# A change to a kernel

A Trainium2 kernel in raw Bass. Each change is traced through the code before it is run; then its result is given, and at the end why.

## The inputs

From the reference program:

~~~python
kernel_name = 'mk_sandwich_d1_jaxref_r4_68d77b'
~~~

The reference program's inputs, by name, type and shape:

~~~text
L0_attn_x: float32 [2, 4096, 256]
L0_attn_W_in: float32 [256, 1024]
L0_attn_conv_w: float32 [512, 1, 4]
L0_attn_conv_b: float32 [512]
L0_attn_W_xproj: float32 [512, 48]
L0_attn_W_dt: float32 [16, 512]
L0_attn_b_dt: float32 [512]
L0_attn_A_log: float32 [512, 16]
L0_attn_D_skip: float32 [512]
L0_attn_W_out: float32 [512, 256]
L0_ffn_router: float32 [256, 8]
L0_ffn_experts_gate: float32 [8, 256, 128]
L0_ffn_experts_up: float32 [8, 256, 128]
L0_ffn_experts_down: float32 [8, 128, 256]
L0_ffn_shared_gate: float32 [256, 256]
L0_ffn_shared_up: float32 [256, 256]
L0_ffn_shared_down: float32 [256, 256]
~~~

## The kernel

This version passes the check below. Parts that the changes do not touch are left out, as marked.

~~~python
from contextlib import ExitStack
import concourse.bass as bass
from concourse import mybir
class Stage:
    def __init__(self, sem, per):
        self.sem, self.per = sem, per
    def at(self, chunk, k=None):
        value = chunk * self.per + (self.per if k is None else k)
        return max(value, 0)
def mamba_moe_kernel(nc, x, w_in, conv_w, conv_b, w_xproj, w_dt, b_dt, a_log, d_skip, w_out,
                     router, e_gate, e_up, e_down, s_gate, s_up, s_down, out):
    f32 = mybir.dt.float32
    ALU, ACT, X = mybir.AluOpType, mybir.ActivationFunctionType, mybir.AxisListType.X
    P = 128
    BATCH, LENGTH, DM = x.shape
    DI, TAPS = conv_w.shape[0], conv_w.shape[2]
    NS = a_log.shape[1]
    RANK = w_dt.shape[0]
    E = router.shape[1]
    T = 512
    NT = T // P
    KM = DM // P
    J = DI // P
    SH = s_gate.shape[1] // P
    F = SH + E
    CHUNKS = BATCH * LENGTH // T
    EPS = 1e-5
    ROW_B, ROW_DT, ROW_C, ROW_K = 0, 32, 64, 96
    XD_ROWS = ROW_C + NS
    HTS = 2
    DAS = 2
    HS = 3
    with ExitStack() as ctx:
        def sb(name, shape, dt=f32):
            return ctx.enter_context(nc.sbuf_tensor(name, shape, dt))
        def ps(name):
            return ctx.enter_context(nc.psum_tensor(name, [P, 512], f32))
        def stage(name, per):
            return Stage(ctx.enter_context(nc.semaphore(name)), per)
        WIN = sb("w_in_sb", [P, KM, 2 * DI])
        WG = sb("w_gate_sb", [P, KM, F, P])
        WU = sb("w_up_sb", [P, KM, F, P])
        WD = sb("w_down_sb", [P, F, DM])
        WO = sb("w_out_sb", [P, J, DM])
        WX = sb("w_xproj_sb", [P, J, XD_ROWS])
        WDT = sb("w_dt_sb", [P, DI])
        WR = sb("router_sb", [P, KM, E])
        CW = sb("conv_w_sb", [P, J, TAPS])
        CB_ = sb("conv_b_sb", [P, J])
        BDT = sb("b_dt_sb", [P, J])
        DSK = sb("d_skip_sb", [P, J])
        ANEG = sb("a_neg", [P, J, NS])
        EPS4, HALF4, ONE = sb("eps", [P, NT]), sb("minus_half", [P, NT]), sb("one", [P, 1])
        MINUS4 = sb("minus_one", [P, NT])
        VE = {w: sb(f"var_eps_{w}", [P, NT]) for w in ("xa", "o", "x1", "y")}
        IDN = sb("ident", [P, P])
        RANKS = sb("ranks", [P, E])
        XA = sb("xa", [P, NT, DM])
        ZB = sb("z_buf", [P, J, T])
        XN = ZB[:, 0:2, :].rearrange("p j t -> p (j t)").rearrange("p (a d) -> p a d", a=NT)
        XT = ZB[:, 2:4, :]
        HALO = sb("halo", [P, BATCH, J, TAPS - 1])
        HEAD = sb("head", [P, J, TAPS - 1])
        HEAD1, HEAD2 = sb("head1", [P, J, 2]), sb("head2", [P, J, 1])
        U = sb("u", [P, 2, J, T])
        YD = sb("y_d", [P, J, T])
        SZ = sb("silu_z", [P, 2, J, T])
        DL = sb("delta", [P, 2, J, T])
        DU = sb("delta_u", [P, J, T])
        XD = sb("x_dbl", [P, 2, T])
        CT = sb("c_t", [P, 2, NT, NS])
        BB = sb("b_rows", [P, 2, T])
        BU = sb("d_bu", [P, 4, 2, T])
        H = sb("h", [P, HS, J, T])
        CARRY = sb("carry", [P, BATCH, NS, J])
        YT = sb("y_t", [P, NT, DI])
        XR = sb("xr", [P, NT, DM])
        X1T = sb("x1_t", [P, KM, T])
        TG = sb("silu_gate", [P, 2, T])
        HF = sb("hidden", [P, 2, T])
        UP = sb("up", [P, 2, T])
        CB = sb("coef_rows", [P, 2, T])
        ST = {w: sb(f"stats_{w}", [P, NT, 6]) for w in ("xa", "o")}
        ST["x1"] = ST["y"] = ST["o"]
        MV = {w: sb(f"mean_var_{w}", [P, NT, 2]) for w in ("xa", "o", "x1", "y")}
        RS = {w: sb(f"rstd_{w}", [P, NT]) for w in ("xa", "o", "x1", "y")}
        MR = {w: sb(f"mean_rstd_{w}", [P, NT]) for w in ("xa", "o", "x1", "y")}
        R_SMALL = sb("r_small", [P, 4, NT])
        RMAX, RSUM, RINV, R1 = (R_SMALL[:, i, :] for i in range(4))
        RM = sb("r_mask", [P, NT, E])
        COEF = sb("coef", [P, NT, E])
        B_ROWS = nc.dram_tensor("b_rows_hbm", [2, NS, T], f32).ap()
        K_ROWS = nc.dram_tensor("coef_rows_hbm", [2, E, T], f32).ap()
        HT = [ps(f"ht{i}") for i in range(HTS)]
        DN = [ps("dn0"), ps("dn1")]
        RP, RQ, RL = (DN[0][:, 64 + 32 * i:64 + 32 * i + NT * E].rearrange("p (a e) -> p a e", a=NT)
                      for i in range(3))
        DA = [ps(f"d_a{i}") for i in range(DAS)]
        RING = [ps("ring0"), ps("ring1")]
        const_ld, xa_ld = stage("const_ld", 0), stage("xa_ld", 16)
        xr_ld, out_st = stage("xr_ld", 16), stage("out_st", 16)
        bb_ld = [stage(f"bb{i}_ld", 16 * NS // 2) for i in range(2)]
        cb_ld = [stage(f"cb{i}_ld", 16 * E // 2) for i in range(2)]
        b_out, k_out = stage("b_out", 16), stage("k_out", 16)
        zeroed, ident_made, consts = stage("zeroed", 0), stage("ident_made", 0), stage("consts", 0)
        a_exp, ffn_ld = stage("a_exp", 0), stage("ffn_ld", 0)
        ht_full = stage("ht_full", NT * NS)
        full = {w: stage(f"{w}_full", n) for w, n in dict(
            yd=J, xt=KM, xin=J, z=J, x1t=KM, gt=F, up=F, cf=1, xd=1, ct=1, dl=J).items()}
        o_full, rt_full = stage("o_full", NT), stage("rt_full", 1)
        down = stage("down", F)
        ex = stage("ex", NS * J)
        yd, y_first, xt = stage("yd", J), stage("y_first", NT), stage("xt", KM)
        rstd = {w: stage(f"rstd_{w}_s", 2) for w in ("xa", "o", "x1", "y")}
        softplus = stage("softplus", J)
        halo = stage("halo_s", J)
        x1t, tg, up = stage("x1t_s", KM), stage("tg_s", F), stage("up_s", F)
        rex, cff = stage("rex", 1), stage("cff", 1)
        xd, ct = stage("xd_s", 1), stage("ct_s", 1)
        tap0, scaled = stage("tap0", J), stage("scaled", TAPS - 1)
        shift = {w: stage(f"shift_{w}", n) for w, n in dict(xa=2, o=1, x1=2, y=3).items()}
        stream = stage("stream", NT)
        scan, add_c, carry = stage("scan", NS * J), stage("add_c", (NS - 1) * NT), stage("carry_s", NS)
        stats = {w: stage(f"stats_{w}_s", 2 * NT) for w in ("xa", "o", "x1", "y")}
        norm = {w: stage(f"norm_{w}", NT) for w in ("xa", "x1")}
        resid = {w: stage(f"resid_{w}", NT) for w in ("o", "y")}
        y_gate = stage("y_gate", J)
        conv, conv_last = stage("conv", (J - 1) * TAPS), stage("conv_last", TAPS)
        u_s, sz = stage("u_s", J), stage("sz", J)
        RT_STEPS = 18
        rt = stage("rt", RT_STEPS)
        bu = stage("bu", 2 * NS)
        hf = stage("hf", SH + 2 * E)
        du = stage("du", J)
        head = stage("head_s", 6)
        def hf_done(k):
            return k + 1 if k < SH else SH + 2 * (k + 1 - SH)
        def up_used(k):
            return k + 1 if k < SH else hf_done(k) - 1
        SLOTS = NS * NT
        XIN_PE, TAP0_ACT, CONV = (5, 5, 8, 9), (5, 6, 9, 9), (7, 8, 11, 11)
        POOL_J, POOL_CONV = J - 1, 11
        YD_PE, YD_DVE, Y_GATE, OUT_PE = 3, 4, 5, (6, 6, 7, 7)
        O_STATS, X1_STATS, X1T_PE = 9, 10, 11
        PAIR_AT = (12, 21, 31, 41, 50)
        ROUTER_PE, ROUTE_DVE, ROUTE_EXP = 14, (15, 17, 18), 15
        XD_PE, CF_PE, CT_PE = 18, 20, 47
        DL_PE, DL_ACT = (27, 28, 37, 38), (29, 29, 39, 39)
        XA_STATS, XA_RSTD, XA_NORM = (31, 31, 41, 41), 43, 49
        DU_POOL = (58, 58, 60, 60)
        Z_PE, Y_STATS = (56, 57, 60, 61), 60
        SILU = {8: [("u", 0), ("u", 1)], 12: [("u", 2), ("u", 3)], 58: [("z", 0), ("z", 1)], 62: [("z", 2), ("z", 3)]}
        LATER = {13: 16, 22: 25, 28: 31, 32: 35, 42: 45, 51: 54}
        ADDS, todo = {}, iter(range(NT, SLOTS))
        for t in range(2 * NT + 1, SLOTS):
            count = 0 if t in LATER else 2 if t in LATER.values() else 1
            ADDS[t] = [next(todo) for _ in range(count)]
        def yd_bank(j):
            return RING[j] if j < 2 else DN[j - 2]
        def added(c, q):
            if q < NT:
                return y_first.sem, y_first.at(c, q + 1)
            return add_c.sem, add_c.at(c, q - NT + 1)
        def gate_slot(f):
            return PAIR_AT[f // 2] + f % 2
        def silu_slot(f):
            return PAIR_AT[f // 2] + 2
        def up_slot(f):
            return gate_slot(f) + 3
        def hf_slot(f):
            return gate_slot(f) + 5
        def down_slot(f):
            if f // 2 + 1 < len(PAIR_AT):
                return PAIR_AT[f // 2 + 1] + (2, 5)[f % 2]
            return gate_slot(f) + 8
        MIDDLE = ([("xd", 1, 0, 0), ("cf", -1, 0, 1)], [("dl", 1, 0, 0), ("dl", 1, 1, 1)],
                  [("dl", 1, 2, 0), ("dl", 1, 3, 1)], [("ct", 1, 0, 0)], [])
        RING_USE = [("xt", 1, 0, 0), ("xt", 1, 1, 1)]
# ... lines 179 to 185 left out
        def ring_place(what, k):
            return next(i for i, use in enumerate(RING_USE) if use[0] == what and use[2] == k)
        def ring_bank(what, k):
            return RING[RING_USE[ring_place(what, k)][3]]
# ... lines 190 to 203 left out
        def run(body):
            for s in range(-2, CHUNKS + 2):
                body(s, s, s % 2)
        def parts(lo):
            return exists(lo), exists(lo - 1), exists(lo + 1)
        def exists(chunk):
            return 0 <= chunk < CHUNKS
        def tokens(dram, batch, index):
            return dram[batch, bass.ds(index * T, T), :].rearrange("(a p) d -> p a d", p=P)
        block = ctx.enter_context(nc.Block())
        @block.sync
        def _(sp):
# ... lines 216 to 234 left out
            ffn_loads.append((WD[:, SH:F, :], e_down.rearrange("e p c -> p e c")))
            sp.dma_start(XA[:, :, :], tokens(x, 0, 0)).then_inc(xa_ld.sem, 16)
            with nc.allow_non_contiguous_dma(reason="512 values each"):
                for dst, src in loads:
# ... lines 239 to 248 left out
            def b_store(c, r):
                sp.wait_ge(xd.sem, xd.at(c))
                sp.dma_start(B_ROWS[r, :, :], XD[ROW_B:ROW_B + NS, r, :]).then_inc(b_out.sem, 16)
            def b_row(c, r, n):
                if n < 2:
                    if n == 0:
                        sp.wait_ge(b_out.sem, b_out.at(c))
                    sp.wait_ge(bu.sem, bu.at(c - 1, 2 * (n + NS - 2) + 2))
                else:
                    sp.wait_ge(bu.sem, bu.at(c, 2 * (n - 2) + 2))
                sp.dma_start(BB[:, n % 2, :], over_partitions(B_ROWS[r, n:n + 1, :]))\
                  .then_inc(bb_ld[n % 2].sem, 16)
            def coef_row(c, rc, e):
# ... lines 262 to 267 left out
                sp.dma_start(CB[:, e % 2, :], over_partitions(K_ROWS[rc, e:e + 1, :]))\
                  .then_inc(cb_ld[e % 2].sem, 16)
            def over_partitions(row):
                return row.unsqueeze(1).to_broadcast([1, P, T])
            def body(s, lo, r, half):
                with_scan, ffn, prep = parts(lo)
                for t in range(SLOTS):
# ... lines 275 to 280 left out
                    if lo + 2 > 0 and exists(lo + 2) and t == 2:
                        following, transposed = tokens(x, r, half + 1), full["xt"].at(s + 1)
                        sp.wait_ge(full["xt"].sem, transposed)
                        sp.dma_start(XA[:, :, :], following).then_inc(xa_ld.sem, 16)
                    if exists(lo - 2) and t == 3:
                        result, added = tokens(out, r, half - 1), stream.at(s - 2)
# ... lines 287 to 303 left out
        IDENT_MADE = 2 + E
        CONST_LOADS, FFN_LOADS = (7 + 3) * 16, (2 + 4 * KM + 2) * 16
        @block.tensor
        def _(pe):
# ... lines 308 to 324 left out
            def x_t(s, lo):
                pe.wait_ge(norm["xa"].sem, norm["xa"].at(s + 1))
                for k in range(KM):
                    pe.wait_ge(*ring_user_before(s, lo, "xt", k))
                    for a in range(NT):
                        last = nc.tensor.transpose(ring_bank("xt", k)[:, a * P:(a + 1) * P],
                                                   XA[:, a, k * P:(k + 1) * P], IDN[:, :])
                    last.then_inc(full["xt"].sem, 1)
            def x_in(s, lo, j):
                if j == 0:
                    pe.wait_ge(xt.sem, xt.at(s + 1))
                pe.wait_ge(*ring_user_before(s, lo, "xin", j))
                for k in range(KM):
                    last = nc.tensor.matmul(ring_bank("xin", j)[:, :], WIN[:, k, j * P:(j + 1) * P],
                                            XT[:, k, :], start=(k == 0), stop=(k == KM - 1))
                last.then_inc(full["xin"].sem, 1)
# ... lines 341 to 350 left out
            def transpose_y(s, lo, j):
                pe.wait_ge(*added(s - 1, SLOTS - 1))
                if j < 2:
                    pe.wait_ge(*ring_user_before(s, lo, "yd", j))
# ... lines 355 to 373 left out
            def ffn_part(s, lo, t):
                c = s - 1
                if t == YD_PE:
                    for j in range(J):
                        transpose_y(s, lo, j)
                for j in range(J):
                    if t == OUT_PE[j]:
                        project_out(c, j)
                if t == X1T_PE:
                    for a in range(NT):
                        pe.wait_ge(norm["x1"].sem, norm["x1"].at(c, a + 1))
                        for k in range(KM):
                            last = nc.tensor.transpose(DN[k][:, a * P:(a + 1) * P],
                                                       XN[:, a, k * P:(k + 1) * P], IDN[:, :])
                            if a == NT - 1:
                                last.then_inc(full["x1t"].sem, 1)
                if t == ROUTER_PE:
                    pe.wait_ge(x1t.sem, x1t.at(c))
                    for a in range(NT):
                        for k in range(KM):
                            last = nc.tensor.matmul(DN[0][:, a * E:(a + 1) * E],
                                                    X1T[:, k, a * P:(a + 1) * P], WR[:, k, :],
                                                    start=(k == 0), stop=(k == KM - 1))
                    last.then_inc(rt_full.sem, 1)
                for f in range(F):
                    if t == gate_slot(f):
                        if f == 0:
                            pe.wait_ge(x1t.sem, x1t.at(c))
                        pe.wait_ge(*ring_user_before(s, lo, "gt", f))
                        bank = ring_bank("gt", f)
                        for k in range(KM):
                            last = nc.tensor.matmul(bank[:, :], WG[:, k, f, :], X1T[:, k, :],
                                                    start=(k == 0), stop=(k == KM - 1))
                        last.then_inc(full["gt"].sem, 1)
                    if t == up_slot(f):
                        pe.wait_ge(*ring_user_before(s, lo, "up", f))
                        bank = ring_bank("up", f)
                        for k in range(KM):
                            last = nc.tensor.matmul(bank[:, :], WU[:, k, f, :], X1T[:, k, :],
                                                    start=(k == 0), stop=(k == KM - 1))
                        last.then_inc(full["up"].sem, 1)
                    if t == down_slot(f):
                        down_part(c, f)
                if t == CF_PE:
                    pe.wait_ge(rt.sem, rt.at(c))
                    pe.wait_ge(*ring_user_before(s, lo, "cf", 0))
                    bank = ring_bank("cf", 0)
                    for a in range(NT):
                        last = nc.tensor.matmul(bank[0:E, a * P:(a + 1) * P], COEF[:, a, :],
                                                IDN[:, :], start=True, stop=True)
                    last.then_inc(full["cf"].sem, 1)
# ... lines 425 to 434 left out
            def prep_part(s, lo, o, t):
                c = s + 1
                if t == 0:
                    x_t(s, lo)
                for j in range(J):
                    if t == XIN_PE[j]:
                        x_in(s, lo, j)
                for j in range(J):
                    if t == Z_PE[j]:
                        pe.wait_ge(*ring_user_before(s, lo, "z", j))
                        for k in range(KM):
                            last = nc.tensor.matmul(ring_bank("z", j)[:, :], WIN[:, k, DI + j * P:DI + (j + 1) * P],
                                                    XT[:, k, :], start=(k == 0), stop=(k == KM - 1))
                        last.then_inc(full["z"].sem, 1)
                if t == XD_PE:
                    pe.wait_ge(*ring_user_before(s, lo, "xd", 0))
                    for j in range(J):
                        pe.wait_ge(u_s.sem, u_s.at(c, j + 1))
                        last = nc.tensor.matmul(ring_bank("xd", 0)[0:XD_ROWS, :], WX[:, j, :], U[:, o, j, :],
                                                start=(j == 0), stop=(j == J - 1))
                    last.then_inc(full["xd"].sem, 1)
                for j in range(J):
                    if t == DL_PE[j]:
                        if j == 0:
                            pe.wait_ge(xd.sem, xd.at(c))
                        pe.wait_ge(*ring_user_before(s, lo, "dl", j))
                        nc.tensor.matmul(ring_bank("dl", j)[:, :],
                                         WDT[ROW_DT:ROW_DT + RANK, j * P:(j + 1) * P],
                                         XD[ROW_DT:ROW_DT + RANK, o, :], start=True, stop=True)\
                          .then_inc(full["dl"].sem, 1)
                if t == CT_PE:
                    pe.wait_ge(xd.sem, xd.at(c))
                    pe.wait_ge(*ring_user_before(s, lo, "ct", 0))
                    for a in range(NT):
                        last = nc.tensor.matmul(ring_bank("ct", 0)[:, a * NS:(a + 1) * NS],
                                                XD[ROW_C:ROW_C + NS, o, a * P:(a + 1) * P],
                                                IDN[ROW_C:ROW_C + NS, ROW_C:ROW_C + NS],
                                                start=True, stop=True)
                    last.then_inc(full["ct"].sem, 1)
            run(body)
        @block.scalar
        def _(act):
# ... lines 477 to 488 left out
                                     scale=ANEG[:, j, n:n + 1]).then_inc(ex.sem, 1)
            def first_state(s, r, a):
                act.wait_ge(ht_full.sem, ht_full.at(s, a + 1))
                act.wait_ge(ct.sem, ct.at(s))
                act.wait_ge(full["yd"].sem, full["yd"].at(s - 1))
                nc.scalar.activation(YT[:, a, :], HT[a % HTS][:, :], ACT.Copy, scale=CT[:, r, a, 0:1])\
                  .then_inc(y_first.sem, 1)
            def normed(w, c, dst, src):
                act.wait_ge(shift[w].sem, shift[w].at(c))
                if w == "x1":
                    act.wait_ge(resid["o"].sem, resid["o"].at(c))
                for a in range(NT):
                    nc.scalar.activation(dst[:, a, :], src[:, a, :], ACT.Identity,
                                         bias=MR[w][:, a:a + 1], scale=RS[w][:, a:a + 1])\
                      .then_inc(norm[w].sem, 1)
            def shift_result(c):
                act.wait_ge(shift["y"].sem, shift["y"].at(c))
                for a in range(NT):
                    act.wait_ge(resid["y"].sem, resid["y"].at(c, a + 1))
                    nc.scalar.activation(XR[:, a, :], XR[:, a, :], ACT.Identity,
                                         bias=MR["y"][:, a:a + 1]).then_inc(stream.sem, 1)
            def body(s, lo, r):
                with_scan, ffn, prep = parts(lo)
                o = 1 - r
                for t in range(SLOTS):
                    ahead = t + DAS
                    if with_scan and ahead < SLOTS:
                        decay(s, r, ahead)
                    if prep and ahead >= SLOTS:
                        decay(s + 1, o, ahead - SLOTS)
                    if with_scan and NT < t <= 2 * NT:
                        first_state(s, r, t - NT - 1)
                    if exists(lo - 2) and t == 3:
                        shift_result(s - 2)
                    if ffn:
                        ffn_part(s, lo, o, t)
                    if prep:
                        prep_part(s, lo, o, t)
                    if exists(lo + 2) and t == XA_NORM:
                        normed("xa", s + 2, XA, XA)
            def ffn_part(s, lo, o, t):
                c = s - 1
                if t == X1_STATS:
                    normed("x1", c, XN, XR)
                if t == X1T_PE:
                    for k in range(KM):
                        act.wait_ge(full["x1t"].sem, full["x1t"].at(c, k + 1))
                        act.wait_ge(full["up"].sem, full["up"].at(c - 1))
                        nc.scalar.activation(X1T[:, k, :], DN[k][:, :], ACT.Copy)\
                          .then_inc(x1t.sem, 1)
                if t == ROUTE_EXP:
                    act.wait_ge(rt.sem, rt.at(c, 2))
                    nc.scalar.activation(RP[:, :, :], RP[:, :, :], ACT.Exp).then_inc(rex.sem, 1)
                for f in range(F):
                    if t == silu_slot(f):
                        act.wait_ge(full["gt"].sem, full["gt"].at(c, f + 1))
                        act.wait_ge(hf.sem, hf.at(c, up_used(f - 2)) if f >= 2 else hf.at(c - 1, up_used(F + f - 2)))
                        nc.scalar.activation(TG[:, f % 2, :], ring_bank("gt", f)[:, :], ACT.Silu)\
                          .then_inc(tg.sem, 1)
                    if t == up_slot(f) + 1:
                        act.wait_ge(full["up"].sem, full["up"].at(c, f + 1))
                        nc.scalar.activation(UP[:, f % 2, :], ring_bank("up", f)[:, :], ACT.Copy)\
                          .then_inc(up.sem, 1)
                if t == CF_PE + 1:
                    act.wait_ge(full["cf"].sem, full["cf"].at(c))
                    nc.scalar.activation(XD[ROW_K:ROW_K + E, o, :], ring_bank("cf", 0)[0:E, :],
                                         ACT.Copy).then_inc(cff.sem, 1)
            def prep_part(s, lo, o, t):
                c = s + 1
                if t == 1:
                    for k in range(KM):
                        act.wait_ge(full["xt"].sem, full["xt"].at(c, k + 1))
                        nc.scalar.activation(XT[:, k, :], ring_bank("xt", k)[:, :], ACT.Copy)\
                          .then_inc(xt.sem, 1)
                for j in range(J):
                    if t == TAP0_ACT[j]:
                        act.wait_ge(full["xin"].sem, full["xin"].at(c, j + 1))
                        act.wait_ge(head.sem, head.at(c))
                        nc.scalar.activation(HALO[:, o, j, :], ring_bank("xin", j)[:, T - TAPS + 1:], ACT.Copy)\
                          .then_inc(halo.sem, 1)
                        act.wait_ge(yd.sem, yd.at(c - 2))
                        act.wait_ge(du.sem, du.at(c - 2))
                        nc.scalar.activation(U[:, o, j, TAPS - 1:], ring_bank("xin", j)[:, TAPS - 1:], ACT.Identity,
                                             bias=CB_[:, j:j + 1], scale=CW[:, j, TAPS - 1:])\
                          .then_inc(tap0.sem, 1)
                        if j == POOL_J:
                            act.wait_ge(o_full.sem, o_full.at(c - 2))
                            act.wait_ge(conv_last.sem, conv_last.at(c - 1))
                            for k in range(TAPS - 1):
                                back = TAPS - 1 - k
                                nc.scalar.activation(YD[:, k, back:], ring_bank("xin", j)[:, 0:T - back], ACT.Copy,
                                                     scale=CW[:, j, k:k + 1]).then_inc(scaled.sem, 1)
                for what, k in SILU.get(t, ()):
                    if what == "u":
                        if k == POOL_J:
                            act.wait_ge(conv_last.sem, conv_last.at(c))
                        else:
                            act.wait_ge(conv.sem, conv.at(c, TAPS * (k + 1)))
                        nc.scalar.activation(U[:, o, k, :], U[:, o, k, :], ACT.Silu).then_inc(u_s.sem, 1)
                    else:
                        act.wait_ge(full["z"].sem, full["z"].at(c, k + 1))
                        act.wait_ge(y_gate.sem, y_gate.at(s - 1))
                        nc.scalar.activation(SZ[:, o, k, :], ring_bank("z", k)[:, :], ACT.Silu).then_inc(sz.sem, 1)
                if t == XD_PE + 1:
                    act.wait_ge(full["xd"].sem, full["xd"].at(c))
                    act.wait_ge(b_out.sem, b_out.at(c - 2))
                    nc.scalar.activation(XD[0:XD_ROWS, o, :], ring_bank("xd", 0)[0:XD_ROWS, :], ACT.Copy)\
                      .then_inc(xd.sem, 1)
                for j in range(J):
                    if t == DL_ACT[j]:
                        act.wait_ge(full["dl"].sem, full["dl"].at(c, j + 1))
                        act.wait_ge(du.sem, du.at(c - 2))
                        nc.scalar.activation(DL[:, o, j, :], ring_bank("dl", j)[:, :], ACT.Softplus,
                                             bias=BDT[:, j:j + 1]).then_inc(softplus.sem, 1)
                if t == CT_PE + 1:
                    act.wait_ge(full["ct"].sem, full["ct"].at(c))
                    act.wait_ge(add_c.sem, add_c.at(c - 2))
                    nc.scalar.activation(CT[:, o, :, :].rearrange("p a n -> p (a n)"),
                                         ring_bank("ct", 0)[:, 0:NT * NS], ACT.Copy).then_inc(ct.sem, 1)
            run(body)
        @block.vector
        def _(dve):
            nc.vector.memset(WX[:, :, :], 0.0)
            nc.vector.memset(HALO[:, :, :, :], 0.0)
            nc.vector.memset(CARRY[:, :, :, :], 0.0)
            nc.vector.memset(ONE[:, :], 1.0)
            nc.vector.memset(HALF4[:, :], -0.5)
            nc.vector.memset(MINUS4[:, :], -1.0)
            nc.vector.memset(EPS4[:, :], EPS).then_inc(zeroed.sem, 1)
            dve.wait_ge(const_ld.sem, CONST_LOADS)
            dve.wait_ge(ident_made.sem, IDENT_MADE)
            dve.wait_ge(a_exp.sem, 1)
            nc.vector.tensor_scalar(ANEG[:, :, :], ANEG[:, :, :], -1.0, None, ALU.mult).then_inc(consts.sem, 1)
            dve.wait_ge(consts.sem, 1)
            def scan_step(s, r, n, j):
                dve.wait_ge(ex.sem, ex.at(s, n * J + j + 1))
                if j % 2 == 0:
                    dve.wait_ge(bu.sem, bu.at(s, 2 * n + j // 2 + 1))
                if j == 0:
                    dve.wait_ge(ht_full.sem, ht_full.at(s, NT * (n - HS + 1)))
                    dve.wait_ge(carry.sem, carry.at(s, n - HS + 1))
                nc.vector.tensor_tensor_scan(H[:, (NS * s + n) % HS, j, :], DA[(n * J + j) % DAS][:, :],
                                             BU[:, (2 * n + j // 2) % 4, j % 2, :],
                                             CARRY[:, r, n, j:j + 1], ALU.mult, ALU.add)\
                  .then_inc(scan.sem, 1)
            def add_state(c, r, q):
                n, a = q // NT, q % NT
                dve.wait_ge(ht_full.sem, ht_full.at(c, q + 1))
                dve.wait_ge(*added(c, q - NT))
                nc.vector.scalar_tensor_tensor(YT[:, a, :], HT[q % HTS][:, :], CT[:, r, a, n:n + 1],
                                               YT[:, a, :], ALU.mult, ALU.add).then_inc(add_c.sem, 1)
            def skip_u(c, o, j, prepared):
                dve.wait_ge(conv_last.sem, conv_last.at(prepared))
                dve.wait_ge(full["yd"].sem, full["yd"].at(c, j + 1))
                dve.wait_ge(o_full.sem, o_full.at(c - 1))
                nc.vector.scalar_tensor_tensor(YD[:, j, :], U[:, o, j, :], DSK[:, j:j + 1], yd_bank(j)[:, :],
                                               ALU.mult, ALU.add).then_inc(yd.sem, 1)
            def moments(w, c, a, tile):
                nc.vector.bn_stats(ST[w][:, a, :], tile).then_inc(stats[w].sem, 1)
            def moments_end(w, c):
                dve.wait_ge(stats[w].sem, stats[w].at(c, NT))
                dve.wait_ge(shift[w].sem, shift[w].at(c - 1))
                for a in range(NT):
                    nc.vector.bn_aggr(MV[w][:, a, :], ST[w][:, a, :]).then_inc(stats[w].sem, 1)
            def add_stream_o(c, a):
                dve.wait_ge(xr_ld.sem, xr_ld.at(c))
                dve.wait_ge(rstd["o"].sem, rstd["o"].at(c))
                nc.vector.scalar_tensor_tensor(XR[:, a, :], dn(a), RS["o"][:, a:a + 1], XR[:, a, :],
                                               ALU.mult, ALU.add).then_inc(resid["o"].sem, 1)
            def add_stream_y(c, a):
                dve.wait_ge(rstd["y"].sem, rstd["y"].at(c))
                nc.vector.scalar_tensor_tensor(XR[:, a, :], dn(a), RS["y"][:, a:a + 1], XR[:, a, :],
                                               ALU.mult, ALU.add).then_inc(resid["y"].sem, 1)
            def dn(a):
                return DN[a // 2][:, (a % 2) * DM:(a % 2 + 1) * DM]
            def body(s, lo, r):
                with_scan, ffn, prep = parts(lo)
                o = 1 - r
                for t in range(SLOTS):
                    if with_scan:
                        scan_step(s, r, t // J, t % J)
                    if ffn:
                        ffn_part(s - 1, o, t, s if with_scan else s - 1)
                    if prep:
                        conv_part(s + 1, o, t)
                    if with_scan and t in ADDS:
                        for q in ADDS[t]:
                            add_state(s, r, q)
                    for a in range(NT):
                        if exists(lo + 2) and t == XA_STATS[a]:
                            dve.wait_ge(xa_ld.sem, xa_ld.at(s + 2))
                            moments("xa", s + 2, a, XA[:, a, :])
                            if a == NT - 1:
                                moments_end("xa", s + 2)
                    if ffn and t == 0:
                        add_state(s - 1, o, SLOTS - NT - 1)
                    if exists(lo - 2) and t == 0:
                        for a in range(NT):
                            add_stream_y(s - 2, a)
                    if ffn and t in (1, 2):
                        for a in (2 * t - 2, 2 * t - 1):
                            add_state(s - 1, o, SLOTS - NT + a)
            def over(t):
                return t.unsqueeze(2).to_broadcast([P, NT, E])
            def route(c, i):
                if i == 2:
                    dve.wait_ge(rex.sem, rex.at(c))
                elif i > 0:
                    dve.wait_ge(rt.sem, rt.at(c, i))
                logits = DN[0][:, 0:NT * E].rearrange("p (a e) -> p a e", a=NT)
                if i == 0:
                    dve.wait_ge(rt_full.sem, rt_full.at(c))
                    last = nc.vector.tensor_reduce(RMAX, logits, X, ALU.max)
                elif i == 1:
                    last = nc.vector.tensor_tensor(RP[:, :, :], logits, over(RMAX), ALU.subtract)
                elif i == 2:
                    last = nc.vector.tensor_reduce(RSUM, RP[:, :, :], X, ALU.add)
                elif i == 3:
                    last = nc.vector.reciprocal(RINV, RSUM)
                elif i == 4:
                    last = nc.vector.tensor_tensor(RP[:, :, :], RP[:, :, :], over(RINV), ALU.mult)
                elif i in (5, 11):
                    src = RP if i == 5 else RL
                    last = nc.vector.tensor_reduce(R1, src[:, :, :], X, ALU.max)
                elif i in (6, 12):
                    src = RP if i == 6 else RL
                    last = nc.vector.tensor_tensor(RQ[:, :, :], src[:, :, :], over(R1), ALU.is_equal)
                elif i in (7, 13):
                    last = nc.vector.tensor_tensor(RQ[:, :, :], RQ[:, :, :], RANKS[:, :].unsqueeze(1).to_broadcast([P, NT, E]), ALU.mult)
                elif i in (8, 14):
                    last = nc.vector.tensor_reduce(R1, RQ[:, :, :], X, ALU.max)
                elif i in (9, 15):
                    dst = RM if i == 9 else RQ
                    last = nc.vector.tensor_tensor(dst[:, :, :], RQ[:, :, :], over(R1), ALU.is_equal)
                elif i == 10:
                    last = nc.vector.scalar_tensor_tensor(RL[:, :, :], RM[:, :, :], -4.0, RP[:, :, :],
                                                          ALU.mult, ALU.add)
                elif i == 16:
                    last = nc.vector.tensor_tensor(RM[:, :, :], RM[:, :, :], RQ[:, :, :], ALU.add)
                else:
                    last = nc.vector.tensor_tensor(COEF[:, :, :], RM[:, :, :], RP[:, :, :], ALU.mult)
                last.then_inc(rt.sem, 1)
            def ffn_part(c, o, t, prepared):
                if t == YD_DVE:
                    for j in range(J):
                        skip_u(c, o, j, prepared)
                if t == O_STATS:
                    for a in range(NT):
                        dve.wait_ge(o_full.sem, o_full.at(c, 2 * (a // 2) + 2))
                        moments("o", c, a, dn(a))
                    moments_end("o", c)
                if t == X1_STATS:
                    for a in range(NT):
                        add_stream_o(c, a)
                    for a in range(NT):
                        dve.wait_ge(resid["o"].sem, resid["o"].at(c, a + 1))
                        moments("x1", c, a, XR[:, a, :])
                    moments_end("x1", c)
                if t == ROUTE_DVE[0]:
                    route(c, 0)
                    route(c, 1)
                for half in range(2):
                    if t == ROUTE_DVE[1 + half]:
                        for i in range(8):
                            route(c, 8 * half + 2 + i)
                if t == Y_STATS:
                    dve.wait_ge(down.sem, down.at(c))
                    for a in range(NT):
                        moments("y", c, a, dn(a))
                    moments_end("y", c)
            def conv_head(c, o, j, done):
                dve.wait_ge(tap0.sem, tap0.at(c, j + 1))
                dve.wait_ge(head.sem, head.at(c))
                nc.vector.scalar_tensor_tensor(U[:, o, j, 0:TAPS - 1], ring_bank("xin", j)[:, 0:TAPS - 1],
                                               CW[:, j, TAPS - 1:], HEAD[:, j, :],
                                               ALU.mult, ALU.add).then_inc(done.sem, 1)
            def conv_part(c, o, t):
                if t == CONV[POOL_J]:
                    dve.wait_ge(scaled.sem, scaled.at(c))
                    conv_head(c, o, POOL_J, conv_last)
                for j in range(POOL_J):
                    if t == CONV[j]:
                        conv_head(c, o, j, conv)
                        for i in range(TAPS - 1):
                            k = TAPS - 2 - i
                            back = TAPS - 1 - k
                            dve.wait_ge(conv.sem, conv.at(c, TAPS * j + i + 1))
                            nc.vector.scalar_tensor_tensor(U[:, o, j, back:], ring_bank("xin", j)[:, 0:T - back],
                                                           CW[:, j, k:k + 1], U[:, o, j, back:],
                                                           ALU.mult, ALU.add).then_inc(conv.sem, 1)
            run(body)
        @block.gpsimd
        def _(pool):
            nc.gpsimd.memset(IDN[:, :], 0.0).then_inc(ident_made.sem, 1)
            pool.wait_ge(ident_made.sem, 1)
            nc.gpsimd.affine_select(out=IDN[:, :], in_=IDN[:, :], compare_op=ALU.not_equal, fill=1.0,
                                    base=0, pattern=[[-1, P]], channel_multiplier=1)\
              .then_inc(ident_made.sem, 1)
            for e in range(E):
                nc.gpsimd.memset(RANKS[:, e:e + 1], float(E - e)).then_inc(ident_made.sem, 1)
            pool.wait_ge(zeroed.sem, 1)
            pool.wait_ge(consts.sem, 1)
            def before_chunk(c, o):
                def taps(k, width):
                    return CW[:, :, k:k + 1].to_broadcast([P, J, width])
                pool.wait_ge(halo.sem, halo.at(c - 2))
                pool.wait_ge(conv.sem, conv.at(c - 1))
                pool.wait_ge(conv_last.sem, conv_last.at(c - 1))
                nc.gpsimd.tensor_tensor(HEAD[:, :, :], HALO[:, o, :, :], taps(0, 3), ALU.mult).then_inc(head.sem, 1)
                nc.gpsimd.tensor_tensor(HEAD1[:, :, :], HALO[:, o, :, 1:], taps(1, 2), ALU.mult)\
                  .then_inc(head.sem, 1)
                nc.gpsimd.tensor_tensor(HEAD2[:, :, :], HALO[:, o, :, 2:], taps(2, 1), ALU.mult)\
                  .then_inc(head.sem, 1)
                pool.wait_ge(head.sem, head.at(c, 3))
                nc.gpsimd.tensor_tensor(HEAD[:, :, 0:2], HEAD[:, :, 0:2], HEAD1[:, :, :], ALU.add)\
                  .then_inc(head.sem, 1)
                pool.wait_ge(head.sem, head.at(c, 4))
                nc.gpsimd.tensor_tensor(HEAD[:, :, 0:1], HEAD[:, :, 0:1], HEAD2[:, :, :], ALU.add)\
                  .then_inc(head.sem, 1)
                pool.wait_ge(head.sem, head.at(c, 5))
                nc.gpsimd.tensor_tensor(HEAD[:, :, :], HEAD[:, :, :],
                                        CB_[:, :].unsqueeze(2).to_broadcast([P, J, TAPS - 1]), ALU.add)\
                  .then_inc(head.sem, 1)
            def rstd_of(w, c):
                used = (norm if w in norm else resid)[w]
                pool.wait_ge(stats[w].sem, stats[w].at(c))
                pool.wait_ge(used.sem, used.at(c - 1))
                nc.gpsimd.tensor_tensor(VE[w][:, :], MV[w][:, :, 1], EPS4[:, :], ALU.add)\
                  .then_inc(rstd[w].sem, 1)
                pool.wait_ge(rstd[w].sem, rstd[w].at(c, 1))
                nc.gpsimd.tensor_tensor(RS[w][:, :], VE[w][:, :], HALF4[:, :], ALU.pow)\
                  .then_inc(rstd[w].sem, 1)
                if w == "y":
                    pool.wait_ge(stream.sem, stream.at(c - 1))
                pool.wait_ge(rstd[w].sem, rstd[w].at(c))
                if w == "o":
                    pool.wait_ge(shift["y"].sem, shift["y"].at(c - 1))
                nc.gpsimd.tensor_tensor(MR[w][:, :], MV[w][:, :, 0], RS[w][:, :], ALU.mult)\
                  .then_inc(shift[w].sem, 1)
                if w == "y":
                    pool.wait_ge(shift["y"].sem, shift["y"].at(c, 1))
                    pool.wait_ge(shift["o"].sem, shift["o"].at(c))
                    nc.gpsimd.tensor_tensor(MR["y"][:, :], MR["y"][:, :], MR["o"][:, :], ALU.add)\
                      .then_inc(shift["y"].sem, 1)
                if w != "o":
                    pool.wait_ge(shift[w].sem, shift[w].at(c, 2 if w == "y" else 1))
                    nc.gpsimd.tensor_tensor(MR[w][:, :], MR[w][:, :], MINUS4[:, :], ALU.mult)\
                      .then_inc(shift[w].sem, 1)
            def inflow(s, n, h):
                pool.wait_ge(bb_ld[n % 2].sem, bb_ld[n % 2].at(s, 16 * (n // 2 + 1)))
                if n == 0:
                    pool.wait_ge(du.sem, du.at(s, 2 * h + 2))
                if n < 2:
                    pool.wait_ge(scan.sem, scan.at(s - 1, (n + NS - 2) * J + 2 * h + 2))
                else:
                    pool.wait_ge(scan.sem, scan.at(s, (n - 2) * J + 2 * h + 2))
                nc.gpsimd.tensor_tensor(BU[:, (2 * n + h) % 4, :, :], DU[:, 2 * h:2 * h + 2, :],
                                        BB[:, n % 2, :].unsqueeze(1).to_broadcast([P, 2, T]),
                                        ALU.mult).then_inc(bu.sem, 1)
            def body(s, lo, r):
                with_scan, ffn, prep = parts(lo)
                o = 1 - r
                for t in range(SLOTS):
                    n = t // NT
                    if t == 0 and ffn:
                        keep_state(s - 1, o, NS - 1)
                    if t > 0 and t % NT == 0 and with_scan:
                        keep_state(s, r, n - 1)
                    if with_scan and n + 1 < NS and t % 2 == 0:
                        inflow(s, n + 1, t % NT // 2)
                    if ffn and t == 60:
                        rstd_of("y", s - 1)
                    if ffn and t == Y_GATE:
                        for j in range(J):
                            gate_y(s - 1, o, j)
                    if ffn and t == O_STATS:
                        rstd_of("o", s - 1)
                    if ffn and t == X1_STATS:
                        rstd_of("x1", s - 1)
                    if prep and t == POOL_CONV:
                        add_taps(s + 1, o, POOL_J)
                    if exists(lo + 2) and t == XA_RSTD:
                        rstd_of("xa", s + 2)
                    for f in range(F):
                        if ffn and t == hf_slot(f):
                            hidden(s - 1, f)
                    if prep and t == 1:
                        before_chunk(s + 1, o)
                    if prep:
                        prep_part(s + 1, s, o, t)
            def add_taps(c, o, j):
                for i in range(TAPS - 1):
                    k = TAPS - 2 - i
                    back = TAPS - 1 - k
                    pool.wait_ge(scaled.sem, scaled.at(c))
                    pool.wait_ge(conv_last.sem, conv_last.at(c, i + 1))
                    nc.gpsimd.tensor_tensor(U[:, o, j, back:], U[:, o, j, back:], YD[:, k, back:], ALU.add)\
                      .then_inc(conv_last.sem, 1)
            def keep_state(c, r, n):
                pool.wait_ge(scan.sem, scan.at(c, (n + 1) * J))
                nc.gpsimd.tensor_tensor(CARRY[:, r, n, :], H[:, (NS * c + n) % HS, :, T - 1],
                                        ONE[:, 0:1].to_broadcast([P, J]), ALU.mult).then_inc(carry.sem, 1)
            def gate_y(c, o, j):
                pool.wait_ge(yd.sem, yd.at(c, j + 1))
                pool.wait_ge(sz.sem, sz.at(c))
                nc.gpsimd.tensor_tensor(YD[:, j, :], YD[:, j, :], SZ[:, o, j, :], ALU.mult).then_inc(y_gate.sem, 1)
            def hidden(c, f):
                pool.wait_ge(tg.sem, tg.at(c, f + 1))
                pool.wait_ge(up.sem, up.at(c, f + 1))
                pool.wait_ge(down.sem, down.at(c, f - 1))
                nc.gpsimd.tensor_tensor(HF[:, f % 2, :], TG[:, f % 2, :], UP[:, f % 2, :], ALU.mult).then_inc(hf.sem, 1)
                if f >= SH:
                    pool.wait_ge(hf.sem, hf.at(c, hf_done(f) - 1))
                    e = f - SH
                    pool.wait_ge(cb_ld[e % 2].sem, cb_ld[e % 2].at(c, 16 * (e // 2 + 1)))
                    nc.gpsimd.tensor_tensor(HF[:, f % 2, :], HF[:, f % 2, :], CB[:, e % 2, :], ALU.mult)\
                      .then_inc(hf.sem, 1)
            def prep_part(c, s, o, t):
                for j in range(J):
                    if t == DU_POOL[j]:
                        pool.wait_ge(softplus.sem, softplus.at(c, j + 1))
                        pool.wait_ge(u_s.sem, u_s.at(c, j + 1))
                        pool.wait_ge(bu.sem, bu.at(s, 2 * NS - 1 + j // 2))
                        nc.gpsimd.tensor_tensor(DU[:, j, :], DL[:, o, j, :], U[:, o, j, :], ALU.mult)\
                          .then_inc(du.sem, 1)
                if t in (59, 62):
                    inflow(c, 0, (t - 59) // 3)
            run(body)
_INS = ["L0_attn_x", "L0_attn_W_in", "L0_attn_conv_w", "L0_attn_conv_b", "L0_attn_W_xproj",
# ... lines 918 to 920 left out
def kernel(**inputs):
# ... lines 922 to 927 left out
    for name in _INS:
        a = _np.ascontiguousarray(inputs[name])
        arrays[name + "_in"] = a
        args.append(nc.dram_tensor(name + "_in", a.shape, _mybir.dt.from_np(a.dtype),
                                   kind="ExternalInput").ap())
    shape = inputs["L0_attn_x"].shape
    args.append(nc.dram_tensor("out", shape, _mybir.dt.float32, kind="ExternalOutput").ap())
# ... lines 935 to 938 left out
~~~

## The check

Each version is built for the chip and then run in the instruction-level simulator with its race detector on. The run must end, and the outputs must be finite and agree with the reference within bounds. A version can fail by a data race, a semaphore race, a deadlock, NaN or inf, wrong values, a read of memory that it has not written, or a refusal by the build. The simulator fills memory that was never written with NaN and refuses most reads of bytes that still belong to an earlier tile.

## Change 1, to the kernel above

~~~diff
--- before.py
+++ after.py
@@ -80,9 +80,12 @@
         HF = sb("hidden", [P, 2, T])
         UP = sb("up", [P, 2, T])
         CB = sb("coef_rows", [P, 2, T])
-        ST = {w: sb(f"stats_{w}", [P, NT, 6]) for w in ("xa", "o")}
+        ST = {"o": sb("stats_o", [P, NT, 6])}
         ST["x1"] = ST["y"] = ST["o"]
-        MV = {w: sb(f"mean_var_{w}", [P, NT, 2]) for w in ("xa", "o", "x1", "y")}
+        MV = {w: sb(f"mean_var_{w}", [P, NT, 2]) for w in ("o", "x1", "y")}
+        SUMS, SQUARES, MINUS_MEAN = (sb(f"{w}_xa", [P, NT]) for w in ("sums", "squares", "minus_mean"))
+        ROW, MINUS_ROW = sb("row", [P, NT]), sb("minus_row", [P, NT])
+        ASIDE = sb("aside", [P, DM])
         RS = {w: sb(f"rstd_{w}", [P, NT]) for w in ("xa", "o", "x1", "y")}
         MR = {w: sb(f"mean_rstd_{w}", [P, NT]) for w in ("xa", "o", "x1", "y")}
         R_SMALL = sb("r_small", [P, 4, NT])
@@ -111,17 +114,18 @@
         down = stage("down", F)
         ex = stage("ex", NS * J)
         yd, y_first, xt = stage("yd", J), stage("y_first", NT), stage("xt", KM)
-        rstd = {w: stage(f"rstd_{w}_s", 2) for w in ("xa", "o", "x1", "y")}
+        rstd = {w: stage(f"rstd_{w}_s", n) for w, n in dict(xa=3, o=2, x1=2, y=2).items()}
+        sum_xa, mean_xa, square_xa = stage("sum_xa", NT), stage("mean_xa", 1), stage("square_xa", NT)
         softplus = stage("softplus", J)
         halo = stage("halo_s", J)
         x1t, tg, up = stage("x1t_s", KM), stage("tg_s", F), stage("up_s", F)
         rex, cff = stage("rex", 1), stage("cff", 1)
         xd, ct = stage("xd_s", 1), stage("ct_s", 1)
         tap0, scaled = stage("tap0", J), stage("scaled", TAPS - 1)
-        shift = {w: stage(f"shift_{w}", n) for w, n in dict(xa=2, o=1, x1=2, y=3).items()}
+        shift = {w: stage(f"shift_{w}", n) for w, n in dict(xa=1, o=1, x1=2, y=3).items()}
         stream = stage("stream", NT)
         scan, add_c, carry = stage("scan", NS * J), stage("add_c", (NS - 1) * NT), stage("carry_s", NS)
-        stats = {w: stage(f"stats_{w}_s", 2 * NT) for w in ("xa", "o", "x1", "y")}
+        stats = {w: stage(f"stats_{w}_s", 2 * NT) for w in ("o", "x1", "y")}
         norm = {w: stage(f"norm_{w}", NT) for w in ("xa", "x1")}
         resid = {w: stage(f"resid_{w}", NT) for w in ("o", "y")}
         y_gate = stage("y_gate", J)
@@ -146,11 +150,11 @@
         ROUTER_PE, ROUTE_DVE, ROUTE_EXP = 14, (15, 17, 18), 15
         XD_PE, CF_PE, CT_PE = 18, 20, 47
         DL_PE, DL_ACT = (27, 28, 37, 38), (29, 29, 39, 39)
-        XA_STATS, XA_RSTD, XA_NORM = (31, 31, 41, 41), 43, 49
+        XA_SUM, XA_MEAN, XA_SQUARE, XA_RSTD, XA_NORM = (27, 27, 28, 28), 30, (37, 37, 38, 38), 43, 49
         DU_POOL = (58, 58, 60, 60)
         Z_PE, Y_STATS = (56, 57, 60, 61), 60
         SILU = {8: [("u", 0), ("u", 1)], 12: [("u", 2), ("u", 3)], 58: [("z", 0), ("z", 1)], 62: [("z", 2), ("z", 3)]}
-        LATER = {13: 16, 22: 25, 28: 31, 32: 35, 42: 45, 51: 54}
+        LATER = {13: 16, 22: 25, 28: 31, 32: 35, 38: 41, 42: 45, 51: 54}
         ADDS, todo = {}, iter(range(NT, SLOTS))
         for t in range(2 * NT + 1, SLOTS):
             count = 0 if t in LATER else 2 if t in LATER.values() else 1
@@ -501,6 +505,18 @@
                     nc.scalar.activation(dst[:, a, :], src[:, a, :], ACT.Identity,
                                          bias=MR[w][:, a:a + 1], scale=RS[w][:, a:a + 1])\
                       .then_inc(norm[w].sem, 1)
+            def row_sum(c, a):
+                act.wait_ge(xa_ld.sem, xa_ld.at(c))
+                act.wait_ge(mean_xa.sem, mean_xa.at(c - 1))
+                nc.scalar.activation(XA[:, a, :], XA[:, a, :], ACT.Copy, accum_out=SUMS[:, a:a + 1])\
+                  .then_inc(sum_xa.sem, 1)
+            def row_square(c, a):
+                act.wait_ge(mean_xa.sem, mean_xa.at(c))
+                act.wait_ge(rstd["xa"].sem, rstd["xa"].at(c - 1))
+                act.wait_ge(sum_xa.sem, sum_xa.at(c))
+                act.wait_ge(square_xa.sem, square_xa.at(c, a))
+                nc.scalar.activation(ASIDE[:, :], XA[:, a, :], ACT.Square, bias=MINUS_MEAN[:, a:a + 1],
+                                     accum_out=SQUARES[:, a:a + 1]).then_inc(square_xa.sem, 1)
             def shift_result(c):
                 act.wait_ge(shift["y"].sem, shift["y"].at(c))
                 for a in range(NT):
@@ -524,6 +540,11 @@
                         ffn_part(s, lo, o, t)
                     if prep:
                         prep_part(s, lo, o, t)
+                    for a in range(NT):
+                        if exists(lo + 2) and t == XA_SUM[a]:
+                            row_sum(s + 2, a)
+                        if exists(lo + 2) and t == XA_SQUARE[a]:
+                            row_square(s + 2, a)
                     if exists(lo + 2) and t == XA_NORM:
                         normed("xa", s + 2, XA, XA)
             def ffn_part(s, lo, o, t):
@@ -614,6 +635,8 @@
             nc.vector.memset(ONE[:, :], 1.0)
             nc.vector.memset(HALF4[:, :], -0.5)
             nc.vector.memset(MINUS4[:, :], -1.0)
+            nc.vector.memset(ROW[:, :], 1.0 / DM)
+            nc.vector.memset(MINUS_ROW[:, :], -1.0 / DM)
             nc.vector.memset(EPS4[:, :], EPS).then_inc(zeroed.sem, 1)
             dve.wait_ge(const_ld.sem, CONST_LOADS)
             dve.wait_ge(ident_made.sem, IDENT_MADE)
@@ -674,20 +697,6 @@
                     if with_scan and t in ADDS:
                         for q in ADDS[t]:
                             add_state(s, r, q)
-                    for a in range(NT):
-                        if exists(lo + 2) and t == XA_STATS[a]:
-                            dve.wait_ge(xa_ld.sem, xa_ld.at(s + 2))
-                            moments("xa", s + 2, a, XA[:, a, :])
-                            if a == NT - 1:
-                                moments_end("xa", s + 2)
-                    if ffn and t == 0:
-                        add_state(s - 1, o, SLOTS - NT - 1)
-                    if exists(lo - 2) and t == 0:
-                        for a in range(NT):
-                            add_stream_y(s - 2, a)
-                    if ffn and t in (1, 2):
-                        for a in (2 * t - 2, 2 * t - 1):
-                            add_state(s - 1, o, SLOTS - NT + a)
             def over(t):
                 return t.unsqueeze(2).to_broadcast([P, NT, E])
             def route(c, i):
@@ -834,6 +843,24 @@
                     pool.wait_ge(shift[w].sem, shift[w].at(c, 2 if w == "y" else 1))
                     nc.gpsimd.tensor_tensor(MR[w][:, :], MR[w][:, :], MINUS4[:, :], ALU.mult)\
                       .then_inc(shift[w].sem, 1)
+            def mean_of_xa(c):
+                pool.wait_ge(sum_xa.sem, sum_xa.at(c))
+                pool.wait_ge(square_xa.sem, square_xa.at(c - 1))
+                pool.wait_ge(shift["xa"].sem, shift["xa"].at(c - 1))
+                nc.gpsimd.tensor_tensor(MINUS_MEAN[:, :], SUMS[:, :], MINUS_ROW[:, :], ALU.mult).then_inc(mean_xa.sem, 1)
+            def rstd_of_xa(c):
+                pool.wait_ge(square_xa.sem, square_xa.at(c))
+                pool.wait_ge(norm["xa"].sem, norm["xa"].at(c - 1))
+                nc.gpsimd.tensor_tensor(SQUARES[:, :], SQUARES[:, :], ROW[:, :], ALU.mult).then_inc(rstd["xa"].sem, 1)
+                pool.wait_ge(rstd["xa"].sem, rstd["xa"].at(c, 1))
+                nc.gpsimd.tensor_tensor(VE["xa"][:, :], SQUARES[:, :], EPS4[:, :], ALU.add)\
+                  .then_inc(rstd["xa"].sem, 1)
+                pool.wait_ge(rstd["xa"].sem, rstd["xa"].at(c, 2))
+                nc.gpsimd.tensor_tensor(RS["xa"][:, :], VE["xa"][:, :], HALF4[:, :], ALU.pow)\
+                  .then_inc(rstd["xa"].sem, 1)
+                pool.wait_ge(rstd["xa"].sem, rstd["xa"].at(c))
+                nc.gpsimd.tensor_tensor(MR["xa"][:, :], MINUS_MEAN[:, :], RS["xa"][:, :], ALU.mult)\
+                  .then_inc(shift["xa"].sem, 1)
             def inflow(s, n, h):
                 pool.wait_ge(bb_ld[n % 2].sem, bb_ld[n % 2].at(s, 16 * (n // 2 + 1)))
                 if n == 0:
@@ -867,8 +894,10 @@
                         rstd_of("x1", s - 1)
                     if prep and t == POOL_CONV:
                         add_taps(s + 1, o, POOL_J)
+                    if exists(lo + 2) and t == XA_MEAN:
+                        mean_of_xa(s + 2)
                     if exists(lo + 2) and t == XA_RSTD:
-                        rstd_of("xa", s + 2)
+                        rstd_of_xa(s + 2)
                     for f in range(F):
                         if ffn and t == hf_slot(f):
                             hidden(s - 1, f)
~~~

### Trace

1. The diff, hunk by hunk.
 - Buffers: `ST["xa"]` and `MV["xa"]` go. `SUMS`, `SQUARES`, `MINUS_MEAN`, `ROW`, `MINUS_ROW` ([P, NT]) and `ASIDE` ([P, DM]) come.
 - Semaphores: `rstd["xa"]` per 2 to 3, `shift["xa"]` per 2 to 1, `stats["xa"]` gone, and `sum_xa`, `mean_xa`, `square_xa` new.
 - Slots: `XA_STATS` is replaced by `XA_SUM`, `XA_MEAN`, `XA_SQUARE`. `LATER` gains `38: 41`.
 - Scalar: `row_sum` and `row_square` are defined and called from `body`.
 - Vector set-up: two memsets, `ROW` and `MINUS_ROW`.
 - Vector `body`: 14 lines removed, being the `XA_STATS` loop, the `add_state` at t == 0, the `add_stream_y` loop, and the `add_state` pairs at t in (1, 2).
 - Pool: `mean_of_xa` and `rstd_of_xa` defined, called at slots 30 and 43.

2. Sizes. `XN` views 2*T = 1024 elements as NT*DM, so DM = 256 and KM = 2. Four-entry slot tuples give J = 4. `PAIR_AT` has five pairs, so F = 10. Slots reach 62 and NT = 4, so NS = 16 and SLOTS = 64, with E = 8, SH = 2 and TAPS = 4 fitting the layout.

3. Does SBUF still fit? Bytes per partition before the change:
 - WIN 8192, WG/WU/WD 30720, WO 4096, WX 1280, WDT 2048, small weights, constants and `IDN` about 1092: 47428.
 - XA 4096, ZB 8192, halo and heads 192: 59908.
 - U 16384, YD 8192, SZ 16384, DL 16384, DU 8192, XD 4096, CT 512, BB 4096, BU 16384, H 24576, CARRY 512: 175620.
 - YT 8192, XR 4096, X1T 4096, TG/HF/UP/CB 16384: 208388.
 - Statistics and routing 768: 209156.
 The change adds 1024 + 80 and removes 128, giving 210132. The Trainium skill's SBUF page gives about 208 KiB usable, 212992 bytes. More than 2,000 bytes stay free, which fits.

4. Are the new statistics ordered? For chunk 0 at s = -2: `row_sum` waits `xa_ld.at(0)` = 16 and `mean_xa.at(-1)` = 0, and four copies bring `sum_xa` to 4. Pool `mean_of_xa` waits `sum_xa` 4 and increments `mean_xa` to 1. `row_square(0, a)` waits `mean_xa` 1, `sum_xa` 4 and `square_xa.at(0, a)` = a, so the writes to `ASIDE` are serialised. Pool `rstd_of_xa` waits `square_xa` 4, raises `rstd["xa"]` to 1, 2, 3, each waited on before the next read, then `shift["xa"]` to 1. `normed("xa", 0, ...)` waits `shift["xa"].at(0)` = 1. Counts match the new periods.

5. Do later trips overwrite anything still in use? For chunk 1, `SUMS` waits `mean_xa.at(0)` = 1, after its reader. `MINUS_MEAN` waits `square_xa.at(0)` = 4 and `shift["xa"].at(0)` = 1, covering both readers. `SQUARES` waits `rstd["xa"].at(0)` = 3. `RS` and `MR` are rewritten after `norm["xa"].at(0)` = 4. `VE["xa"]` is covered by `rstd` 3 through `square_xa`. Nothing is open.

6. Operand checks. Every new operand is fp32 in SBUF, so the pool never touches PSUM. Scalar activations have an accumulator output and a [P, 1] bias, both forms the Trainium skill lists for ScalarE. Squares are of x - mean, and `ROW` = 1/256 turns the sum into the variance; `MINUS_MEAN * RS` is the bias formerly built by three operations. `ROW` and `MINUS_ROW` are written before the memset that raises `zeroed`, and the pool also waits on `consts`.

7. Which callers go with the removed vector block? The moments for `xa` are replaced by step 4. Are the other three parts called anywhere else? In the printed vector block `add_stream_y` is defined, and its sole call was `add_stream_y(s - 2, a)`, now deleted. The remaining `add_state` call is `for q in ADDS[t]: add_state(s, r, q)`.

8. Does the altered `LATER` make `ADDS` cover the missing q values? `ADDS` runs over t = 9..63, which is 55 slots. Each key of `LATER` takes 0 and each value takes 2, so the new pair 38/41 is neutral. The total stays 55, q = 4 to 58. The deleted lines did q = 59 at t == 0 (`SLOTS - NT - 1`), then q = 60, 61 at t = 1 and 62, 63 at t = 2. Five additions per chunk are gone, out of (NS - 1) * NT = 60.

9. Who waits for them? `transpose_y` begins with `pe.wait_ge(*added(s - 1, SLOTS - 1))`. For s = 1 that is `add_c.at(0, 63 - 4 + 1)` = 60. Chunk 0 supplies at most 55 increments, from `.then_inc(add_c.sem, 1)` in `add_state`. Tensor therefore halts at s = 1, t = 3 unless chunk 1 supplies five more.

10. Can chunk 1's additions fill the count? The vector queue at s = 1 first reaches t = `YD_DVE` = 4, where `skip_u` waits `full["yd"].at(0, j + 1)`. Only the y transposes for chunk 0 produce that, and they stand behind the wait for 60. The first `ADDS` slot is t = 9, after t = 4 on the same strictly in-order queue. With a single chunk there are no later additions at all. The cycle is closed: tensor waits for `add_c` 60, and vector waits for `full["yd"]` 1.

11. A second unmet wait: `shift_result` waits `resid["y"].at(c, a + 1)`, incremented only in `add_stream_y`, which nobody calls. `rstd_of("y", 1)` would also wait on it. This lies at s = 2, later than step 10.

12. Could another failure come before? Up to s = 1, t = 3 the removed `add_state` calls accumulate into `YT`, and its consumer `transpose_y` waits on a count that never arrives, so it does not read early. The rest of `transpose_y`, `transpose_state` and `ring_user_before` is left out; no unseen line of the tensor queue can add an increment made by the printed vector `add_state`.

13. Weighing: the new scalar and pool statistics hold together and the space fits. The missing five additions per chunk stall the tensor and vector queues on every schedule at s = 1, ahead of the missing `resid["y"]`. The forecast is a deadlock, with no race or wrong value expected before it.

Verdict before the run: it deadlocks (chance of passing: 2 in 100).

### Result

The version deadlocked.

~~~text
DeadlockException: Deadlock detected!
simulate(): machine quiescent with 19 timeline(s) still parked — deadlock:
  Core 0: PE waits for DVE, DVE waits for ACT, ACT waits for PE.
  Core 0: PE is stuck at I-1451 (Matmult, kernel.py:352): add_c
~~~

## Trying a fix

Steps 8 to 10 found this: PE is stuck at I-1451 on `add_c`, because `transpose_y` needs 60 and `ADDS` supplies 55. The patch must restore the five `add_state` calls and, for step 11, the deleted `add_stream_y` calls, in their former places.

~~~diff
--- before.py
+++ after.py
@@ -698,4 +698,12 @@
                         for q in ADDS[t]:
                             add_state(s, r, q)
+                    if ffn and t == 0:
+                        add_state(s - 1, o, SLOTS - NT - 1)
+                    if exists(lo - 2) and t == 0:
+                        for a in range(NT):
+                            add_stream_y(s - 2, a)
+                    if ffn and t in (1, 2):
+                        for a in (2 * t - 2, 2 * t - 1):
+                            add_state(s - 1, o, SLOTS - NT + a)
             def over(t):
                 return t.unsqueeze(2).to_broadcast([P, NT, E])
~~~

The restored calls supply q = 59 to 63 before `YD_DVE` = 4, so `add_c` reaches 60 per chunk, and `resid["y"]` again gets NT increments. They run in the kernel's original order. The `xa` statistics stay on Scalar and Pool. What remains open is that the new statistics and the pair 38/41 have not yet run for a full chunk; their counts and waits were found closed, so a pass is likely. Chance of passing: 90 in 100.

The patched version passed the check.

The pass confirms that the restored calls meet the waits on `add_c` and `resid["y"]`; it was not run on a chip. The try says "PE is stuck at I-1451 on `add_c`, because `transpose_y` needs 60". The message's kernel.py:352 falls, by the shown markers plus the diff's offset, in left-out lines before `transpose_y`. The patch cures the fault, leaves the new `xa` statistics in place and gives up nothing of them. No run tested either restored group alone. The try also says that the new statistics and the pair 38/41 "have not yet run for a full chunk". The failing run had passed them: every value of `add_c` up to 55 could be reached, so the stop comes after chunk 0's last scans, past the `xa` statistics of chunks 0 and 1 and slots 38 and 41 of s = 0. That run did not get far enough to compare the outputs.

## Why change 1 failed

By the shown markers, kernel.py:352 lies in left-out lines before `transpose_y`, so the stop is likely in the state transposes. If the bank `HT[q % HTS]` is reused after `added(c, q - HTS)`, q = 61 needs 56, one more than the 55 supplied. ACT then likely waits for `full["xt"]` at t == 1; the exponentials stop ahead of slot 4, so `scan_step` waits for `ex`.

The rule comes from the code: a wait is never met if the increments it needs are issued nowhere, or only behind that same wait. Chunk 1's additions could raise `add_c` further, but they start at t = 9, behind the stalled queues. Before the change, the tail calls in the vector `body` at t == 0 and t in (1, 2) supplied the missing counts. The same rule governs the second fault, the unmet wait on `resid["y"]`, which the deleted `add_stream_y` loop had raised. The Trainium skill's hang page lists an unsatisfiable set of semaphore waits as a cause of hangs, so a chip would hang too (not run).

The trace in hindsight. The forecast of a deadlock was right. Steps 7 and 8 decided it.
Step 9, "Tensor therefore halts at s = 1, t = 3", misplaces the stop: PE parks at an earlier line, likely a state transpose needing 56.
Step 10, "vector waits for `full["yd"]` 1": the message has DVE waiting for ACT, and ACT for PE. Step 12 inherits the place, t = 3, from step 9.
Step 6, "formerly built by three operations": it was two, as `shift["xa"]` had period 2.
Step 12 leaned on left-out lines, which can hold an earlier wait. The second fault, in step 11, is real in the failing version and absent from the patched version. The patched version's pass also bears out the space and the new statistics, in the simulator only.

To carry over. When a change removes a block from a loop body, list every call in it and recount each semaphore's increments per chunk against the largest value waited for. To place the stop, look for the earliest waiter on that semaphore, bank reuse included.
